# A change to a kernel

A Trainium2 kernel in raw Bass. Each change is traced through the code before it is run; then its result is given, and at the end why.

## The inputs

From the reference program:

~~~python
kernel_name = 'mk_perceiver_d2_seqx_r4_64f019'
~~~

The reference program's inputs, by name, type and shape:

~~~text
x: float32 [16, 64, 256]
ctx_1024: float32 [16, 256, 256]
mask_BxS2_ik0: int32 [16, 256]
L0_xattn_ln_l_w: float32 [256]
L0_xattn_ln_l_b: float32 [256]
L0_xattn_ln_c_w: float32 [256]
L0_xattn_ln_c_b: float32 [256]
L0_xattn_Wq: float32 [256, 1024]
L0_xattn_Wkv: float32 [256, 2048]
L0_xattn_Wo: float32 [1024, 256]
L0_xattn_bo: float32 [256]
L0_attn_wq: float32 [256, 64]
L0_attn_bq: float32 [64]
L0_attn_wqc: float32 [64, 128]
L0_attn_bqc: float32 [128]
L0_attn_wqr: float32 [256, 128]
L0_attn_bqr: float32 [128]
L0_attn_wkv: float32 [256, 64]
L0_attn_bkv: float32 [64]
L0_attn_wkr: float32 [256, 128]
L0_attn_bkr: float32 [128]
L0_attn_wkc: float32 [64, 128]
L0_attn_bkc: float32 [128]
L0_attn_wv: float32 [64, 256]
L0_attn_bv: float32 [256]
L0_attn_wo: float32 [256, 256]
L0_attn_bo: float32 [256]
L0_ffn_ln1_g: float32 [256]
L0_ffn_ln1_b: float32 [256]
L0_ffn_ln2_g: float32 [256]
L0_ffn_ln2_b: float32 [256]
L0_ffn_Wq: float32 [256, 256]
L0_ffn_Wk: float32 [256, 256]
L0_ffn_Wv: float32 [256, 256]
L0_ffn_Wo: float32 [256, 256]
L0_ffn_Wg: float32 [256, 8]
L0_ffn_W1: float32 [8, 256, 1024]
L0_ffn_b1: float32 [8, 1024]
L0_ffn_W2: float32 [8, 1024, 256]
L0_ffn_b2: float32 [8, 256]
L1_xattn_Wq: float32 [256, 256]
L1_xattn_bq: float32 [256]
L1_xattn_Wk: float32 [256, 256]
L1_xattn_bk: float32 [256]
L1_xattn_Wv: float32 [256, 256]
L1_xattn_bv: float32 [256]
L1_xattn_Wo: float32 [256, 256]
L1_xattn_bo: float32 [256]
L1_attn_W_Q: float32 [256, 256]
L1_attn_W_K: float32 [256, 256]
L1_attn_W_V: float32 [256, 256]
L1_attn_W_O: float32 [256, 256]
L1_ffn_k0: bool [512, 1024]
L1_ffn_k1: bool [1024, 1024]
L1_ffn_k2: bool [1024, 256]
L1_ffn_s0: float32 []
L1_ffn_s1: float32 []
L1_ffn_s2: float32 []
~~~

## The kernel

This version passes the check below. Parts that the changes do not touch are left out, as marked.

~~~python
from contextlib import ExitStack
import numpy as np
import concourse.bass as bass
from concourse import mybir
F32 = mybir.dt.float32
F32R = mybir.dt.float32r
BF16 = mybir.dt.bfloat16
U8 = mybir.dt.uint8
U32 = mybir.dt.uint32
I32 = mybir.dt.int32
ALU = mybir.AluOpType
ACT = mybir.ActivationFunctionType
AX_X = mybir.AxisListType.X
P = 128
B, N, D, S = 16, 64, 256, 256
T = B * N // P
KD = D // P
H = 16
INNER = 1024
VW = 66
XVW = 18
E, F = 8, 1024
# ... lines 23 to 28 left out
C_IDENT, C_HEAD, C_PAR, C_CAUSAL, C_COS, C_SIN, C_IOTA, C_ROW0 = np.cumsum([0, 128, 8, 2, 64, 128, 128, 8])
C_ALL = C_ROW0 + 128
# ... lines 31 to 36 left out
def build(nc, a, out):
    with ExitStack() as ctx:
# ... lines 39 to 47 left out
        ps = ctx.enter_context(nc.psum_tensor("ps", [P, 8, 512], F32))
        x = sb("x_res", [P, T, D])
        cst = sb("cst", [P, C_ALL])
        col = sb("col", [P, COL_ALL])
        rows = sb("rows", [P, 3, D])
        ident = cst[:, C_IDENT:C_IDENT + P]
        identb = sb("identb", [P, P], BF16)
        causalb = sb("causalb", [P, N], BF16)
        one_row = sb("one_row", [P, P], BF16)
        pick_row = sb("pick_row", [P, 2, P], BF16)
# ... lines 58 to 60 left out
        exp_next = sb("exp_next", [P, 1])
        row_is = sb("row_is", [P, 8])
# ... lines 63 to 117 left out
        before = sb("before", [P, P], BF16)
        ones = sb("ones", [P, P], BF16)
# ... lines 120 to 124 left out
        class X0:
            cin = sb("x0cin", [P, 2, 4, D])
            cn = sb("x0cn", [P, 4, D])
            lat = sb("x0lat", [P, D])
# ... lines 129 to 143 left out
            wv_lo = nc.alloc_sbuf_tensor_at("x0wv_lo", [P, KD, INNER], F32R, offset=at[0])
            wv = sb("x0wv", [P, KD, INNER])
            wv_hi = sb("x0wv_hi", [P, KD, INNER], F32R)
# ... lines 147 to 150 left out
        class SB:
            hT = sb("sa_hT", [P, KD, P])
# ... lines 153 to 202 left out
        class X1:
            cin = nc.alloc_sbuf_tensor_at("x1cin", [P, 2, 4, D], F32, offset=u_at)
            cT_hi, cT_lo = (nc.alloc_sbuf_tensor_at("x1cT_" + n, [P, KD, 512], F32R, offset=mark1 + o) for n, o in (("hi", 0), ("lo", 4 * D * 4)))
            w_hi, w_lo = (nc.alloc_sbuf_tensor_at("x1w_" + n, [P, KD, 2, D], F32R, offset=mark1 + 8 * KD * F + o) for n, o in (("hi", 0), ("lo", 4 * D * 4)))
# ... lines 207 to 226 left out
        ld = {k: sem("ld_" + k) for k in ("x", "rest", "const", "x0q", "x0k", "x0v", "x0o", "mla", "sq0", "sq1", "xw", "pad", "wg", "b2", "zero")}
# ... lines 228 to 235 left out
        setup = sem("setup")
        pool_setup = sem("pool_setup")
        ln_stats, ln_aggr, ln_eps, ln_rstd = (sem(k) for k in ("ln_stats", "ln_aggr", "ln_eps", "ln_rstd"))
        ln_done = sem("ln_done")
# ... lines 240 to 262 left out
        def ln_apply(dve, srcs, dsts, idx):
# ... lines 264 to 266 left out
            last.then_inc(ln_done, 1)
# ... lines 268 to 270 left out
        for _t in range(LEAD, T):
# ... lines 272 to 282 left out
        def routed(span, n):
            return span == 0 and n < 2 * T and is_ffn(n)
        ROWS = {(k, _t): n * T + _t for k, n in (("mla", 0), ("mlp", 5)) for _t in range(T)}
# ... lines 286 to 292 stand in the diff
        for _n in range(-2, 2 * T + 2):
            _order += [_n + 3] * (_n + 3 < 2 * T) + [("moe", _n - 2)] * (is_ffn(_n - 2) and _n - 2 < 2 * T)
        ROW_APPLIED = {k: i + 1 for i, k in enumerate(_order)}
        ROW_APPLIED.update({2 * T + _t: 4 * T + _t + 1 for _t in range(T)})
# ... lines 297 to 338 left out
            def wait_emptied(self, eng, t, k):
                eng.wait_ge(*self.emptied[self.at[t, k]])
            def wait_filled(self, eng, t, k):
                eng.wait_ge(self.fill, self.at[t, k] + 1)
            def wait_free(self, pe, t, k):
                n = self.at[t, k] - len(self.banks)
                if n >= 0:
                    pe.wait_ge(*self.emptied[n])
        class SA:
            fill = sem("sa_fill")
# ... lines 349 to 361 left out
            exp = sem("sa_exp")
# ... lines 363 to 365 left out
        class C0:
            fill, by_act, by_dve = SA.fill, SA.by_act, SA.by_dve
            A_hi = sem("c0_A_hi")
            w_hi = sem("c0_w_hi")
            w_lo = sem("c0_w_lo")
            cT_hi = sem("c0_cT_hi")
            cT_lo = sem("c0_cT_lo")
            ones = sem("c0_ones")
            scores = sem("c0_scores")
            exp = sem("c0_exp")
            clip = sem("c0_clip")
            pv = sem("c0_pv")
            rinv = sem("c0_rinv")
# ... lines 379 to 388 stand in the diff
                FILLS += [(("x0", t + 1), k) for k in ("q0", "q1", "A00", "A01")] + [(("x0", t), "T0")]
                FILLS += [(("x0", t + 1), k) for k in ("A10", "A11", "v0", "A20", "A21")] + [(("x0", t), "T1")]
                FILLS += [(("x0", t + 1), k) for k in ("v1", "A30", "A31")] + [(("x0", t), "y")]
            else:
# ... lines 393 to 406 stand in the diff
            for _n in range(_lo - (0 if _lo else 1), _hi + (1 if _lo else 4)):
                def _at(m, *kinds):
                    return [(m, k) for k in kinds if _lo <= m < _hi]
                def _routed(m, k):
                    return [(m, k)] if routed(_lo, m) else []
                def _ff(kind, *which):
                    return [(("ff", t), kind) for t in which] if _lo else []
# ... lines 414 to 434 left out
        def wait_emptied(eng, t, k):
            RS.wait_emptied(eng, ("x0", t), k)
        def wait_filled(eng, t, k):
            RS.wait_filled(eng, ("x0", t), k)
        def wait_bank(pe, t, k):
            RS.wait_free(pe, ("x0", t), k)
        S_BANK, PV_BANK = (4, 5), 6
        def pe_x0(pe):
# ... lines 443 to 455 stand in the diff
                    last = nc.tensor.transpose(dst[:, i * P:i * P + P], g.lat[:, i * P:i * P + P], ident)
                last.then_inc(C0.fill, 1)
            def fill_q(t, i):
                if i == 0:
                    if t == 0:
                        pe.wait_ge(ld["x0q"], 16)
                    wait_emptied(pe, t, "lat")
# ... lines 463 to 469 left out
                last.then_inc(C0.fill, 1)
            def fill_K(i):
                if i == 0:
                    pe.wait_ge(ld["x0k"], 16)
                wait_bank(pe, 0, f"K{i}")
# ... lines 475 to 479 left out
                last.then_inc(C0.fill, 1)
            def fill_A(t, gr):
                pg, kc = divmod(gr, KD)
                if gr == 0:
                    if t == 0:
                        wait_emptied(pe, 0, "K2")
                        wait_emptied(pe, 0, "K3")
                    wait_emptied(pe, t, "q0")
# ... lines 488 to 498 left out
            def fill_v(t, i):
                tok, half = i // 2, i % 2
# ... lines 501 to 526 left out
            def values(t, pg):
# ... lines 528 to 531 left out
                if pg == 0:
                    if t == 0:
                        pe.wait_ge(C0.ones, 1)
# ... lines 535 to 542 left out
                last.then_inc(C0.pv, 1)
            def fill_T(t, pg):
# ... lines 545 to 549 left out
                last.then_inc(C0.fill, 1)
            def fill_y(t):
                if t == 0:
                    pe.wait_ge(ld["x0o"], 16)
                wait_emptied(pe, t, "T0")
                wait_emptied(pe, t, "T1")
                wait_bank(pe, t, "y")
                for k in range(8):
                    last = nc.tensor.matmul(bank_of(t, "y")[:, 0:D], g.attT[:, k, :], g.wo[:, k, :], start=(k == 0), stop=(k == 7))
# ... lines 559 to 575 stand in the diff
                    fill_cT(t + 1, 0)
                    fill_cT(t + 1, 1)
                    fill_lat(t + 1)
                for i in range(4, 8):
                    fill_v(t, i)
# ... lines 581 to 597 left out
        def act_x0(act):
            g = X0
            def cT(t):
                wait_filled(act, t, "cT0")
                nc.scalar.activation(g.cT[:, 0, :], bank_of(t, "cT0"), ACT.Identity, bias=vec("ln_c_b", 0), scale=vec("ln_c_w", 0)).then_inc(C0.by_act, 1)
            def lat(t):
                wait_filled(act, t, "lat")
# ... lines 605 to 608 left out
            def q(t):
                wait_filled(act, t, "q0")
                nc.scalar.activation(g.qT[:, 0:4, :], bank_of(t, "q0"), ACT.Copy).then_inc(C0.by_act, 1)
            def K(i):
                wait_filled(act, 0, f"K{i}")
                nc.scalar.activation(g.wkT[:, 2 * i:2 * i + 2, :], bank_of(0, f"K{i}"), ACT.Copy).then_inc(C0.by_act, 1)
            def A_upper(t, gr):
                pg, kc = divmod(gr, KD)
                for par in range(2):
                    wait_filled(act, t, f"A{gr}{par}")
                    nc.scalar.activation(g.A_hi[:, kc, :, pg, par, :, :].rearrange("p b j n -> p j b n"),
                                         bank_of(t, f"A{gr}{par}").rearrange("p (j b n) -> p j b n", j=4, b=2), ACT.Copy).then_inc(C0.A_hi, 1)
            def v(t, i):
                wait_filled(act, t, f"v{i}")
                nc.scalar.activation(g.v[:, i // 2, 0:8, 0:64], bank_of(t, f"v{i}").rearrange("p (h d) -> p h d", h=8), ACT.Copy).then_inc(C0.by_act, 1)
            def exp(t, u):
                act.wait_ge(C0.scores, 8 * t + u + 1)
                nc.scalar.activation(g.pT[:, u, :], ps[:, S_BANK[u % 2], :], ACT.Exp, scale=64.0 ** -0.5).then_inc(C0.exp, 1)
# ... lines 627 to 646 stand in the diff
                exp(t, 2)
                exp(t, 3)
                if nxt:
                    cT(t + 1)
                    lat(t + 1)
# ... lines 652 to 657 left out
                if nxt:
# ... lines 659 to 661 left out
                    A_upper(t + 1, 1)
                    v(t + 1, 0)
                    A_upper(t + 1, 2)
# ... lines 665 to 670 stand in the diff
            for b in range(2):
                nc.vector.tensor_copy(causalTb[64 * b:64 * b + 64, :], tri[64 * b:64 * b + 64, 64 * b:64 * b + 64])
                for hf in range(2):
                    one = row_is[:, 2 * b + hf:2 * b + hf + 1], row_is[:, 4 + 2 * b + hf:5 + 2 * b + hf]
                    last = nc.vector.tensor_tensor(pick_neg[:, hf, 64 * b:64 * b + 64], one[0].broadcast_to((P, N)), one[1].broadcast_to((P, N)), ALU.add)
            last.then_inc(SA.tables, 1)
        def dve_x0(dve):
            g = X0
            def norm(t, part):
# ... lines 680 to 687 left out
                elif part == 2:
                    if t > 0:
                        wait_filled(dve, t - 1, "lat")
                    ln_apply(dve, srcs, dsts, 2 * t)
                    dve.wait_ge(ln_done, 2 * t + 1)
                    ln_statistics(dve, [g.lat[:, :]], 2 * t + 1)
                else:
                    ln_apply(dve, [g.lat[:, :]], [g.lat[:, :]], 2 * t + 1)
# ... lines 696 to 701 stand in the diff
                dve.wait_ge(C0.cT_hi, t + 1)
                nc.vector.tensor_tensor(g.cT_lo[t % 2][:, :, :], g.cT[:, :, :], g.cT_hi[t % 2][:, :, :].bitcast(F32), ALU.subtract).then_inc(C0.cT_lo, 1)
            def q(t):
                wait_filled(dve, t, "q1")
                nc.vector.tensor_copy(g.qT[:, 4:8, :], bank_of(t, "q1")).then_inc(C0.by_dve, 1)
            def K(i):
                wait_filled(dve, 0, f"K{i}")
                nc.vector.tensor_copy(g.wkT[:, 2 * i:2 * i + 2, :], bank_of(0, f"K{i}")).then_inc(C0.by_dve, 1)
            def A_lower(t, gr):
                pg, kc = divmod(gr, KD)
                for par in range(2):
                    dve.wait_ge(C0.A_hi, 8 * t + 2 * gr + par + 1)
                    nc.vector.tensor_tensor(g.A_lo[:, kc, :, pg, par, :, :].rearrange("p b j n -> p j b n"),
                                            bank_of(t, f"A{gr}{par}").rearrange("p (j b n) -> p j b n", j=4, b=2),
                                            g.A_hi[:, kc, :, pg, par, :, :].rearrange("p b j n -> p j b n").bitcast(F32), ALU.subtract).then_inc(C0.by_dve, 1)
            def v(t, i):
                wait_filled(dve, t, f"v{i}")
                nc.vector.tensor_copy(g.v[:, i // 2, 8:16, 0:64], bank_of(t, f"v{i}").rearrange("p (h d) -> p h d", h=8)).then_inc(C0.by_dve, 1)
            def attend(t, pg):
                n = 2 * t + pg
                dve.wait_ge(C0.pv, n + 1)
                pv = ps[:, PV_BANK:PV_BANK + 2, 0:4 * VW].rearrange("p a (j d) -> p a j d", j=4)
                nc.vector.reciprocal(g.rinv[:, :, :], pv[:, :, :, 64]).then_inc(C0.rinv, 1)
                dve.wait_ge(C0.rinv, n + 1)
                nc.vector.tensor_tensor(g.att[:, 4 * pg:4 * pg + 4, :].rearrange("p j (a d) -> p a j d", a=2), pv[:, :, :, 0:64],
                                        g.rinv[:, :, :].rearrange("p a (j o) -> p a j o", o=1).broadcast_to((P, 2, 4, 64)), ALU.mult).then_inc(C0.att, 1)
# ... lines 728 to 730 left out
            def residual(t):
                xt = x[:, t, :]
                wait_filled(dve, t, "y")
                nc.vector.tensor_tensor(xt, bank_of(t, "y")[:, 0:D], xt, ALU.add).then_inc(C0.by_dve, 1)
                wait_emptied(dve, t, "y")
                nc.vector.tensor_tensor(xt, xt, rows[:, 0, :], ALU.add).then_inc(C0.x_done, 1)
# ... lines 737 to 766 stand in the diff
                if more:
                    norm(t + 2, 2)
                v(t, 7)
                if more:
                    norm(t + 2, 3)
                attend(t, 0)
# ... lines 773 to 785 left out
        def pool_x0(pool):
            g = X0
            low, high = float(np.exp(np.float32(-11.0))), float(np.exp(np.float32(11.0)))
            def clip(t, u):
                pool.wait_ge(C0.exp, 8 * t + u + 1)
# ... lines 791 to 795 left out
            nc.gpsimd.memset(ones[:, :], 1.0).then_inc(pool_setup, 1)
            pool.wait_ge(pool_setup, 6)
            nc.gpsimd.affine_select(before[:, :], ones[:, :], [[1, P]], ALU.is_ge, 0.0, base=-1, channel_multiplier=-1).then_inc(pool_setup, 1)
# ... lines 799 to 806 left out
        class C1:
            fill, by_act, by_dve = SA.fill, SA.by_act, SA.by_dve
            w_hi = sem("c1_w_hi")
            w_lo = sem("c1_w_lo")
            ones = sem("c1_ones")
# ... lines 812 to 817 left out
            exp = sem("c1_exp")
            rinv = sem("c1_rinv")
# ... lines 820 to 824 left out
            def wait_emptied(eng, t, k):
                RS.wait_emptied(eng, ("x1", t), k)
            def wait_filled(eng, t, k):
                RS.wait_filled(eng, ("x1", t), k)
            def wait_free(pe, t, k):
                RS.wait_free(pe, ("x1", t), k)
        Q1 = ps[:, 4:8, :]
        def pe_x1(pe):
# ... lines 833 to 844 left out
                    last = nc.tensor.transpose(R1.bank(t, "lat")[:, i * P:i * P + P], h[:, i * P:i * P + P], ident)
# ... lines 846 to 867 left out
            def fill_v(t, i):
                R1.wait_free(pe, t, f"v{i}")
                for j in range(2):
                    tok = 2 * i + j
                    for k in range(KD):
                        for n, (m, w) in enumerate(((g.cT_hi, g.w_hi), (g.cT_hi, g.w_lo), (g.cT_lo, g.w_hi))):
                            last = nc.tensor.matmul(R1.bank(t, f"v{i}")[:, j * D:j * D + D], m[:, k, tok * P:tok * P + P], w[:, k, 1, :],
                                                    start=(k == 0 and n == 0), stop=(k == KD - 1 and n == 2))
                last.then_inc(C1.fill, 1)
# ... lines 877 to 883 left out
            def scores(t, b):
                quad_free(t, b, False)
                if b == 0:
                    R1.wait_emptied(pe, t, "q")
                    R1.wait_emptied(pe, t, "k0")
                    R1.wait_emptied(pe, t, "k1")
# ... lines 890 to 900 left out
            def fill_neg(t, b):
                pe.wait_ge(C1.neg, 2 * t + b + 1)
                R1.wait_free(pe, t, f"neg{b}")
                nc.tensor.transpose(R1.bank(t, f"neg{b}")[:, 0:N].bitcast(BF16), g.neg[b][:, :, :].rearrange("p r c -> p (r c)"), identb[:, :]).then_inc(C1.fill, 1)
            def exponents(t, b):
                R1.wait_emptied(pe, t, f"neg{b}")
                quad_free(t, b, True)
                for kt in range(2):
                    keys = slice(b * S + kt * P, b * S + kt * P + P)
                    for hf in range(2):
                        at0 = (2 * kt + hf) * P
                        for r in range(4):
                            nc.tensor.matmul(Q1[:, r, at0:at0 + P], pick_row[32 * r:32 * r + 32, hf, :], g.negT[b][32 * r:32 * r + 32, :],
                                             start=True, stop=False, skip_group_check=True)
                        for r in range(4):
                            last = nc.tensor.matmul(Q1[:, r, at0:at0 + P], g.kT[t % 2][32 * r:32 * r + 32, hf, keys],
# ... lines 917 to 937 stand in the diff
                for i in range(KD):
                    last = nc.tensor.transpose(R1.bank(t, "T")[:, i * P:i * P + P], g.att[:, i * P:i * P + P], ident)
                last.then_inc(C1.fill, 1)
            def fill_y(t):
                R1.wait_emptied(pe, t, "T")
                R1.wait_free(pe, t, "y")
                for k in range(KD):
                    last = nc.tensor.matmul(R1.bank(t, "y")[:, 0:D], g.attT[:, k, :], xw[:, k, 3, :], start=(k == 0), stop=(k == KD - 1))
                last.then_inc(C1.fill, 1)
            def tiles():
                fill_k(0, 0)
                fill_k(0, 1)
                fill_v(0, 0)
                fill_v(0, 1)
                fill_lat(0)
                fill_q(0)
                for t in range(T - 1):
# ... lines 955 to 975 stand in the diff
                return scores, fill_pv, fill_neg, fill_T, exponents, fill_y
            return fill_cT, tiles
        def act_x1(act):
            g = X1
            def cT_upper(t, i):
                R1.wait_filled(act, t, f"cT{i}")
                if t > 0:
                    R1.wait_filled(act, t - 1, "v1")
                nc.scalar.activation(g.cT_hi[:, i, :], R1.bank(t, f"cT{i}"), ACT.Copy).then_inc(C1.cT_hi, 1)
            def lat(t):
                R1.wait_filled(act, t, "lat")
                nc.scalar.activation(g.latT[:, :, :], R1.bank(t, "lat")[:, 0:D], ACT.Copy).then_inc(C1.by_act, 1)
            def k(t):
                R1.wait_filled(act, t, "k0")
                nc.scalar.activation(g.kT[t % 2][:, 0, :], R1.bank(t, "k0"), ACT.Identity, bias=vec("xbk", 0)).then_inc(C1.by_act, 1)
            def v(t):
                R1.wait_filled(act, t, "v0")
                nc.scalar.activation(g.v[t % 2][:, 0:2, :, 0:16], R1.bank(t, "v0").rearrange("p (k h d) -> p k h d", k=2, d=16), ACT.Copy).then_inc(C1.by_act, 1)
            def neg(t, b):
                R1.wait_filled(act, t, f"neg{b}")
                nc.scalar.activation(g.negT[b][:, :], R1.bank(t, f"neg{b}")[:, 0:N].bitcast(BF16), ACT.Copy).then_inc(C1.by_act, 1)
            def exps(t, b):
                act.wait_ge(C1.e_ps, 2 * t + b + 1)
                if t > 0:
                    R1.wait_filled(act, t - 1, "pv")
                for kt in range(2):
                    nc.scalar.activation(g.pT[:, b, kt, :, :, :].rearrange("p r f n -> p r (f n)"), Q1[:, :, kt * S:kt * S + S], ACT.Exp,
                                         bias=maskT[:, 2 * t + b, kt:kt + 1], scale=0.25).then_inc(C1.exp, 1)
# ... lines 1004 to 1026 left out
        def dve_x1(dve):
# ... lines 1028 to 1031 left out
            def norm(t):
                if t > 0:
                    R1.wait_filled(dve, t - 1, "lat")
                row_apply(dve, t, x[:, t, :], [h[:, :]], "x1")
            def q(t):
                R1.wait_filled(dve, t, "q")
                if t > 1:
                    dve.wait_ge(C1.e_ps, 2 * (t - 1))
                for i in range(KD):
                    for par in range(2):
                        last = nc.vector.tensor_scalar(g.qbd[t % 2][:, i, :, par, :], R1.bank(t, "q")[:, i * P:i * P + P].rearrange("p (b n) -> p b n", b=2),
                                                       vec("xbq", i), par_of[:, par:par + 1], ALU.add, ALU.mult)
                last.then_inc(C1.by_dve, 1)
            def k(t):
                R1.wait_filled(dve, t, "k1")
                nc.vector.tensor_scalar(g.kT[t % 2][:, 1, :], R1.bank(t, "k1"), vec("xbk", 1), None, ALU.add).then_inc(C1.by_dve, 1)
            def v(t):
                R1.wait_filled(dve, t, "v1")
                nc.vector.tensor_copy(g.v[t % 2][:, 2:4, :, 0:16], R1.bank(t, "v1").rearrange("p (k h d) -> p k h d", k=2, d=16)).then_inc(C1.by_dve, 1)
            def maximum(t, b):
# ... lines 1052 to 1059 left out
                nc.vector.scalar_tensor_tensor(g.neg[b][:, :, 2:4], g.max[:, b, :, :], -1.0, g.neg[b][:, :, 0:2], ALU.mult, ALU.subtract).then_inc(C1.neg, 1)
            def attend(t):
                R1.wait_filled(dve, t, "pv")
                if t > 0:
                    R1.wait_filled(dve, t - 1, "T")
                pv = R1.bank(t, "pv")[:, 0:H * XVW].rearrange("p (h d) -> p h d", h=H)
                nc.vector.reciprocal(g.rinv[:, :], pv[:, :, 16]).then_inc(C1.rinv, 1)
                dve.wait_ge(C1.rinv, t + 1)
                nc.vector.tensor_tensor(g.att[:, :].rearrange("p (h d) -> p h d", h=H), pv[:, :, 0:16],
                                        g.rinv[:, :].rearrange("p (h o) -> p h o", o=1).broadcast_to((P, H, 16)), ALU.mult).then_inc(C1.by_dve, 1)
            def residual(t):
# ... lines 1071 to 1080 left out
            def tiles():
# ... lines 1082 to 1085 left out
                last.then_inc(C1.ones, 1)
# ... lines 1087 to 1089 left out
                norm(0)
                q(0)
                combine(1)
# ... lines 1093 to 1110 stand in the diff
        def pool_x1(pool):
            for t in range(4):
                moe_collect(pool, t)
            for phase, t in X1_ROWS:
                row_rstd(pool, t, X1_ROWS[phase, t] % 2, phase, X1_ROWS[phase, t])
                if phase == "x1" and t + 4 < T:
                    moe_collect(pool, t + 4)
        y_at = ctx_views(a["ctx_1024"])
        def pe_self(pe, span, last):
# ... lines 1120 to 1123 left out
            def fill_hT(n):
                pe.wait_ge(rn_done, ROW_APPLIED[n])
                RS.wait_free(pe, n, "hT")
                for k in range(KD):
                    last = nc.tensor.transpose(RS.bank(n, "hT")[:, k * P:k * P + P], h[:, k * P:k * P + P], ident)
                last.then_inc(SA.fill, 1)
            def fill_lat(n):
                RS.wait_emptied(pe, n, "hT")
                RS.wait_free(pe, n, "lat")
                for k in range(KD):
                    last = nc.tensor.matmul(RS.bank(n, "lat")[:, 0:P], w_mla[:, k, 0:P], g.hT[:, k, :], start=(k == 0), stop=(k == 1))
                last.then_inc(SA.fill, 1)
            def fill_rope(n):
# ... lines 1137 to 1141 left out
                last.then_inc(SA.fill, 1)
# ... lines 1143 to 1148 left out
            def fill_qk(n, what):
# ... lines 1150 to 1157 left out
            def fill_v(n):
                RS.wait_free(pe, n, "v")
                if ITEMS[n][0] == "mla":
                    last = nc.tensor.matmul(RS.bank(n, "v")[:, 0:D], g.cqkvT[:, :], w_mlac[:, 2 * P:2 * P + D], start=True, stop=True)
                else:
                    for k in range(KD):
                        last = nc.tensor.matmul(RS.bank(n, "v")[:, 0:D], g.hT[:, k, :], square(n)[:, k, 2, :], start=(k == 0), stop=(k == 1))
                last.then_inc(SA.fill, 1)
# ... lines 1166 to 1218 left out
            def fill_pv(n, hf):
# ... lines 1220 to 1223 left out
                for hd in range(8 * hf, 8 * hf + 8):
                    r, par = hd // 2 % 4, hd % 2
# ... lines 1226 to 1228 left out
                        last = nc.tensor.matmul(RS.bank(n, "pv")[rows_b, hd * XVW:hd * XVW + XVW], g.pT[rows_b, r, at_p:at_p + N], g.v[n % 3][rows_b, hd, :],
                                                start=True, stop=True, skip_group_check=True)
# ... lines 1231 to 1236 left out
                    last = nc.tensor.transpose(RS.bank(n, "T")[:, k * P:k * P + P], g.att[:, k * P:k * P + P], ident)
                last.then_inc(SA.fill, 1)
            def fill_y(n):
                RS.wait_emptied(pe, n, "T")
                RS.wait_free(pe, n, "y")
                for k in range(KD):
                    w = w_mlao[:, k, :] if ITEMS[n][0] == "mla" else square(n)[:, k, 3, :]
                    last = nc.tensor.matmul(RS.bank(n, "y")[:, 0:D], g.attT[:, k, :], w, start=(k == 0), stop=(k == 1))
                last.then_inc(SA.fill, 1)
# ... lines 1246 to 1251 left out
            def fill_router(n):
# ... lines 1253 to 1256 left out
                last.then_inc(SA.fill, 1)
            def fill_rank(n):
# ... lines 1259 to 1265 left out
                nc.tensor.matmul(dst[:, E:2 * E], ones[:, :], picked_to[:, t, :], start=True, stop=True, skip_group_check=True).then_inc(SA.fill, 1)
            pe.wait_ge(SA.ready, span + 1)
            if span == 0:
# ... lines 1269 to 1280 left out
                fill_v(lo)
                x0_T(T - 1, 1)
                fill_hT(lo + 1)
                x0_y(T - 1)
            else:
# ... lines 1286 to 1311 stand in the diff
                here, ahead, front, back = lo <= n < hi, lo <= n + 1 < hi, n + 2 < hi, lo <= n - 1 < hi
                if here:
                    fill_neg(n)
# ... lines 1315 to 1384 left out
        def act_self(act, span, last):
            lo, hi = SPANS[span]
            g = SB
            def hT(n):
# ... lines 1389 to 1396 left out
            def lat(n):
# ... lines 1398 to 1411 left out
            def q(n):
                RS.wait_filled(act, n, "q")
                for par in range(2):
                    last = nc.scalar.activation(g.qbd[n % 3][:, :, :, par, :], RS.bank(n, "q")[:, 0:D].rearrange("p (k b n) -> p k b n", k=2, b=2), ACT.Copy,
                                                scale=par_of[:, par:par + 1])
                last.then_inc(SA.by_act, 1)
            def v(n):
                RS.wait_filled(act, n, "v")
                nc.scalar.activation(g.v[n % 3][:, :, 0:16], RS.bank(n, "v")[:, 0:D].rearrange("p (h d) -> p h d", h=H), ACT.Copy).then_inc(SA.by_act, 1)
# ... lines 1421 to 1448 left out
            else:
# ... lines 1450 to 1456 left out
                x1_neg(t, 1)
                x1_exps(t, 0)
                v(lo)
# ... lines 1460 to 1467 stand in the diff
                if here:
                    neg(n)
                if span == 1 and n > hi - 3:
# ... lines 1471 to 1505 left out
        def dve_self(dve, span, last):
            lo, hi = SPANS[span]
            g = SB
            def norm(n):
                stage, t = ITEMS[n]
                if n > lo:
                    RS.wait_filled(dve, n - 1, "hT")
                row_apply(dve, t, x[:, t, :], [u[:, t, :], h[:, :]] if stage == "ffn" else [h[:, :]], stage)
# ... lines 1514 to 1522 left out
            def v(n):
                RS.wait_filled(dve, n, "v")
                nc.vector.tensor_copy(g.v[n % 3][:, :, 0:16], RS.bank(n, "v")[:, 0:D].rearrange("p (h d) -> p h d", h=H)).then_inc(SA.by_dve, 1)
            def k(n):
                RS.wait_filled(dve, n, "k")
                nc.vector.tensor_copy(g.kT[n % 3][:, :, :], RS.bank(n, "k")[:, 0:D].rearrange("p (k n) -> p k n", k=KD)).then_inc(SA.by_dve, 1)
# ... lines 1529 to 1537 left out
            def attend(n):
# ... lines 1539 to 1541 left out
                pv = RS.bank(n, "pv")[:, 0:H * XVW].rearrange("p (h d) -> p h d", h=H)
                nc.vector.reciprocal(g.rinv[:, :], pv[:, :, 16]).then_inc(SA.rinv, 1)
                dve.wait_ge(SA.rinv, n + 1)
                nc.vector.tensor_tensor(g.att[:, :].rearrange("p (h d) -> p h d", h=H), pv[:, :, 0:16],
                                        g.rinv[:, :].rearrange("p (h o) -> p h o", o=1).broadcast_to((P, H, 16)), ALU.mult).then_inc(SA.by_dve, 1)
            def residual(n):
# ... lines 1548 to 1563 left out
            if span == 1:
                R1.wait_filled(dve, T - 1, "lat")
            norm(lo)
            dve.wait_ge(SA.ready, span + 1)
            if span == 0:
# ... lines 1569 to 1572 left out
                norm(lo + 1)
                x0_attT(T - 1)
                x0_residual(T - 1)
            else:
                dve_ff_start(dve)
# ... lines 1578 to 1587 stand in the diff
                maximum(lo)
                norm(lo + 2)
                x1_residual(t)
# ... lines 1591 to 1677 left out
        class MO:
# ... lines 1679 to 1685 left out
            exp = sem("mo_exp")
# ... lines 1687 to 1691 left out
            w_hi = sem("mo_w_hi")
# ... lines 1693 to 1711 left out
        for _t in range(T):
# ... lines 1713 to 2345 left out
        def _(act):
            act.wait_ge(ld["const"], 32)
# ... lines 2348 to 2350 left out
            act_moe(act, x1_cT)
            x1 = x1_tiles()
            act_self(act, 1, x1)
# ... lines 2354 to 2368 stand in the diff
            dve_moe(dve, x1_cT)
            x1 = x1_tiles()
            dve_self(dve, 1, x1)
            dve_ff(dve)
        @block.tensor
        def _(pe):
            pe.wait_ge(ld["const"], 32)
            x0 = pe_x0(pe)
# ... lines 2377 to 2379 left out
            x1 = x1_tiles()
# ... lines 2381 to 2384 left out
def _tables(i):
    p = np.arange(P)
    cst = np.zeros((P, C_ALL), np.float32)
# ... lines 2388 to 2397 left out
    half = lambda v: np.concatenate([v[64:], v[:64]])
# ... lines 2399 to 2426 left out
~~~

## The check

Each version is built for the chip and then run in the instruction-level simulator with its race detector on. The run must end, and the outputs must be finite and agree with the reference within bounds. A version can fail by a data race, a semaphore race, a deadlock, NaN or inf, wrong values, a read of memory that it has not written, or a refusal by the build. The simulator fills memory that was never written with NaN and refuses most reads of bytes that still belong to an earlier tile.

## Change 1, to the kernel above

~~~diff
--- before.py
+++ after.py
@@ -286,7 +286,7 @@
         ROWS.update({(NEXT[k], _t): T + n for n, (k, _t) in enumerate(ITEMS[:2 * T])})
         _order = [("x1", 0), ("x1", 1)]
         for _t in range(T):
-            _order += [("x1", _t + 2)] * (_t + 2 < T) + [("attn", _t - 1)] * (_t > 0)
+            _order += [("attn", _t - 1)] * (_t > 0) + [("x1", _t + 2)] * (_t + 2 < T)
         X1_ROWS = {k: 3 * T + n for n, k in enumerate(_order + [("attn", T - 1)])}
         ROWS.update(X1_ROWS)
         _order = [0]
@@ -379,10 +379,10 @@
             att = sem("c0_att")
             y_add = sem("c0_y_add")
             x_done = sem("c0_x_done")
-        FILLS = [(("x0", 0), k) for k in ("cT0", "cT1", "lat", "q0", "q1") + tuple(f"K{i}" for i in range(4)) + tuple(f"A{g}{par}" for g in range(4) for par in range(2))]
+        FILLS = [(("x0", 0), k) for k in ("cT0", "cT1", "K0", "K1", "lat", "K2", "K3", "q0", "q1", "v0", "A00", "A01", "A10", "A11", "v1", "A20", "A21", "A30", "A31")]
         for t in range(T):
             nxt = t + 1 < T
-            FILLS += [(("x0", t), f"v{i}") for i in range(2 * (t > 0), 4)]
+            FILLS += [(("x0", t), f"v{i}") for i in range(2, 4)]
             FILLS += [(("x0", t + 1), k) for k in ("cT0", "cT1", "lat") if nxt]
             FILLS += [(("x0", t), f"v{i}") for i in range(4, 8)]
             if nxt:
@@ -393,14 +393,13 @@
                 FILLS += [(0, "hT"), (("x0", t), "T0"), (0, "lat"), (0, "rope"), (0, "qkc"), (0, "v"), (("x0", t), "T1"), (1, "hT"), (("x0", t), "y")]
         X1_FILLS = [(("x1", 0), k) for k in ("cT0", "cT1", "k0", "k1", "v0", "v1", "lat", "q")]
         for t in range(T - 1):
-            X1_FILLS += [(("x1", t - 1), "pv")] * (t > 0) + [(("x1", t + 1), "cT0"), (("x1", t + 1), "cT1"), (("x1", t), "neg0")]
-            X1_FILLS += [(("x1", t - 1), "T")] * (t > 0) + [(("x1", t + 1), "lat"), (("x1", t + 1), "k0"), (("x1", t), "neg1")]
-            X1_FILLS += [(("x1", t + 1), "k1"), (("x1", t + 1), "q")] + [(("x1", t - 1), "y")] * (t > 0)
-            X1_FILLS += [(("x1", t + 1), "v0"), (("x1", t + 1), "v1")]
+            X1_FILLS += [(("x1", t + 1), "cT0"), (("x1", t + 1), "cT1")] + [(("x1", t - 1), "pv")] * (t > 0) + [(("x1", t), "neg0")]
+            X1_FILLS += [(("x1", t - 1), "T")] * (t > 0) + [(("x1", t + 1), "lat"), (("x1", t + 1), "k0")] + [(("x1", t - 1), "y")] * (t > 0)
+            X1_FILLS += [(("x1", t), "neg1"), (("x1", t + 1), "k1"), (("x1", t + 1), "q"), (("x1", t + 1), "v0"), (("x1", t + 1), "v1")]
         _lo = 2 * T
-        X1_FILLS += [(("x1", T - 2), "pv"), (_lo, "hT"), (("x1", T - 1), "neg0"), (("x1", T - 2), "T"), (_lo, "k"), (_lo, "q"), (("x1", T - 1), "neg1"),
-                     (_lo, "v"), (_lo + 1, "hT"), (("x1", T - 2), "y"), (_lo + 1, "k"), (_lo + 1, "q"), (("x1", T - 1), "pv"), (("x1", T - 1), "T"),
-                     (_lo + 1, "v"), (("x1", T - 1), "y"), (_lo + 2, "hT")]
+        X1_FILLS += [(_lo, "hT"), (_lo, "k"), (("x1", T - 2), "pv"), (("x1", T - 1), "neg0"), (("x1", T - 2), "T"), (_lo, "q"), (("x1", T - 2), "y"),
+                     (("x1", T - 1), "neg1"), (_lo, "v"), (_lo + 1, "hT"), (_lo + 1, "k"), (_lo + 1, "q"), (_lo + 1, "v"), (("x1", T - 1), "pv"),
+                     (("x1", T - 1), "T"), (("x1", T - 1), "y"), (_lo + 2, "hT")]
         for _lo, _hi in SPANS:
             if _lo:
                 FILLS += X1_FILLS
@@ -443,13 +442,14 @@
             g = X0
             def fill_cT(t, i):
                 if i == 0:
-                    pe.wait_ge(ln_done, 2 * t + 2)
+                    pe.wait_ge(ln_done, 2 * t + 1)
                 wait_bank(pe, t, f"cT{i}")
                 dst = bank_of(t, f"cT{i}")
                 for tok in range(4):
                     last = nc.tensor.transpose(dst[:, tok * P:tok * P + P], g.cn[:, tok, i * P:i * P + P], ident)
                 last.then_inc(C0.fill, 1)
             def fill_lat(t):
+                pe.wait_ge(ln_done, 2 * t + 2)
                 wait_bank(pe, t, "lat")
                 dst = bank_of(t, "lat")
                 for i in range(KD):
@@ -559,17 +559,23 @@
                 last.then_inc(C0.fill, 1)
             fill_cT(0, 0)
             fill_cT(0, 1)
+            fill_K(0)
+            fill_K(1)
             fill_lat(0)
+            fill_K(2)
+            fill_K(3)
             fill_q(0, 0)
             fill_q(0, 1)
-            for i in range(4):
-                fill_K(i)
-            for gr in range(4):
-                fill_A(0, gr)
+            fill_v(0, 0)
+            fill_A(0, 0)
+            fill_A(0, 1)
+            fill_v(0, 1)
+            fill_A(0, 2)
+            fill_A(0, 3)
             for t in range(T):
                 nxt = t + 1 < T
                 for i in range(4):
-                    if t == 0 or i > 1:
+                    if i > 1:
                         fill_v(t, i)
                     scores(t, i)
                 if nxt:
@@ -627,20 +633,20 @@
             def attT(t):
                 wait_filled(act, t, "T0")
                 nc.scalar.activation(g.attT[:, 0:4, :], bank_of(t, "T0"), ACT.Copy).then_inc(C0.by_act, 1)
+            nc.scalar.activation(exp_next[:, :], cst[:, 0:1], ACT.Exp)
             cT(0)
+            K(0)
             lat(0)
-            q(0)
-            K(0)
             K(2)
             act.wait_ge(ld["x0v"], 16)
+            for i in range(KD):
+                nc.scalar.activation(g.wv_hi[:, i, :], g.wv[:, i, :], ACT.Copy).then_inc(C0.w_hi, 1)
+            q(0)
+            v(0, 0)
             for gr in range(4):
                 A_upper(0, gr)
-                if gr < KD:
-                    nc.scalar.activation(g.wv_hi[:, gr, :], g.wv[:, gr, :], ACT.Copy).then_inc(C0.w_hi, 1)
             for t in range(T):
                 nxt = t + 1 < T
-                if t == 0:
-                    v(t, 0)
                 exp(t, 0)
                 exp(t, 1)
                 v(t, 2)
@@ -665,6 +671,13 @@
                     A_upper(t + 1, 3)
             return attT
         def self_tables(dve):
+            nc.vector.tensor_copy(identb[:, :], ident).then_inc(setup, 1)
+            nc.vector.tensor_copy(causalb[:, :], cst[:, C_CAUSAL:C_CAUSAL + N]).then_inc(setup, 1)
+            nc.vector.tensor_reduce(row_is[:, :], ident.rearrange("p (r c) -> p c r", c=32)[:, 0:8, :], AX_X, ALU.add).then_inc(setup, 1)
+            dve.wait_ge(setup, 3)
+            nc.vector.tensor_copy(one_row[:, :], row_is[:, 0:1].broadcast_to((P, P)))
+            for i in range(2):
+                nc.vector.tensor_tensor(pick_row[:, i, :], row_is[:, i:i + 1].broadcast_to((P, P)), row_is[:, 2 + i:3 + i].broadcast_to((P, P)), ALU.add)
             route_start(dve)
             dve.wait_ge(SA.tri, 1)
             nc.vector.tensor_scalar(bqc_par[:, :], par_of, vec("bqc"), None, ALU.mult).then_inc(SA.tables, 1)
@@ -696,6 +709,7 @@
             def cT(t):
                 wait_filled(dve, t, "cT1")
                 nc.vector.tensor_scalar(g.cT[:, 1, :], bank_of(t, "cT1"), vec("ln_c_w", 1), vec("ln_c_b", 1), ALU.mult, ALU.add).then_inc(C0.by_dve, 1)
+            def cT_split(t):
                 wait_emptied(dve, t, "cT0")
                 wait_emptied(dve, t, "cT1")
                 nc.vector.tensor_copy(g.cT_hi[t % 2][:, :, :], g.cT[:, :, :]).then_inc(C0.cT_hi, 1)
@@ -737,30 +751,37 @@
                 dve.wait_ge(C0.x_done, t + 1)
                 row_statistics(dve, xt, t % 2, ROW_BASE["mla"] + t)
             dve.sem_inc(rn_rstd, 2)
-            for part in range(4):
-                norm(0, part)
-            nc.vector.memset(g.v[:, :, :, 64:VW], 1.0).then_inc(C0.ones, 1)
+            norm(0, 0)
+            dve.wait_ge(ld["x"], 16)
+            norm(0, 1)
+            norm(0, 2)
+            dve.wait_ge(ld["const"], 32)
+            norm(0, 3)
             cT(0)
-            q(0)
             K(1)
             K(3)
-            for gr in range(4):
-                A_lower(0, gr)
-                if gr < KD:
-                    dve.wait_ge(C0.w_hi, gr + 1)
-                    nc.vector.tensor_tensor(g.wv_lo[:, gr, :], g.wv[:, gr, :], g.wv_hi[:, gr, :].bitcast(F32), ALU.subtract).then_inc(C0.w_lo, 1)
+            cT_split(0)
+            nc.vector.memset(g.v[:, :, :, 64:VW], 1.0).then_inc(C0.ones, 1)
+            for i in range(KD):
+                dve.wait_ge(C0.w_hi, i + 1)
+                nc.vector.tensor_tensor(g.wv_lo[:, i, :], g.wv[:, i, :], g.wv_hi[:, i, :].bitcast(F32), ALU.subtract).then_inc(C0.w_lo, 1)
+            q(0)
+            A_lower(0, 0)
+            A_lower(0, 1)
+            v(0, 1)
+            A_lower(0, 2)
+            A_lower(0, 3)
             for part in range(4):
                 norm(1, part)
             dve.wait_ge(ld["rest"], 32)
             for t in range(T):
                 nxt, more = t + 1 < T, t + 2 < T
-                if t == 0:
-                    v(t, 1)
                 if more:
                     norm(t + 2, 0)
                 v(t, 3)
                 if nxt:
                     cT(t + 1)
+                    cT_split(t + 1)
                 if more:
                     norm(t + 2, 1)
                 v(t, 5)
@@ -917,21 +938,23 @@
                                                     g.qbd[t % 2][32 * r:32 * r + 32, hf, b, :, :].rearrange("p a n -> p (a n)"),
                                                     start=False, stop=True, skip_group_check=True)
                 last.then_inc(C1.e_ps, 1)
-            def fill_pv(t):
-                pe.wait_ge(C1.exp, 4 * t + 4)
-                if t == 0:
-                    pe.wait_ge(C1.ones, 1)
-                R1.wait_emptied(pe, t, "v0")
-                R1.wait_emptied(pe, t, "v1")
-                R1.wait_free(pe, t, "pv")
-                for hd in range(H):
+            def fill_pv(t, half):
+                if half == 0:
+                    pe.wait_ge(C1.exp, 4 * t + 4)
+                    if t == 0:
+                        pe.wait_ge(C1.ones, 1)
+                    R1.wait_emptied(pe, t, "v0")
+                    R1.wait_emptied(pe, t, "v1")
+                    R1.wait_free(pe, t, "pv")
+                for hd in range(8 * half, 8 * half + 8):
                     hf, r, par = hd // 8, hd // 2 % 4, hd % 2
                     for kt in range(2):
                         for b in range(2):
                             last = nc.tensor.matmul(R1.bank(t, "pv")[64 * b:64 * b + 64, hd * XVW:hd * XVW + XVW],
                                                     g.pT[:, b, kt, r, hf, par * N:par * N + N], g.v[t % 2][:, 2 * b + kt, hd, :],
                                                     start=(kt == 0), stop=(kt == 1), skip_group_check=True)
-                last.then_inc(C1.fill, 1)
+                if half == 1:
+                    last.then_inc(C1.fill, 1)
             def fill_T(t):
                 R1.wait_emptied(pe, t, "pv")
                 R1.wait_free(pe, t, "T")
@@ -955,21 +978,23 @@
                     old = t > 0
                     scores(t, 0)
                     if old:
-                        fill_pv(t - 1)
+                        fill_pv(t - 1, 0)
                     fill_cT(t + 1, 0)
                     fill_cT(t + 1, 1)
+                    if old:
+                        fill_pv(t - 1, 1)
                     scores(t, 1)
                     fill_neg(t, 0)
                     if old:
                         fill_T(t - 1)
                     fill_lat(t + 1)
                     fill_k(t + 1, 0)
+                    if old:
+                        fill_y(t - 1)
                     fill_neg(t, 1)
                     exponents(t, 0)
                     fill_k(t + 1, 1)
                     fill_q(t + 1)
-                    if old:
-                        fill_y(t - 1)
                     exponents(t, 1)
                     fill_v(t + 1, 0)
                     fill_v(t + 1, 1)
@@ -1093,18 +1118,18 @@
                 dve.wait_ge(C1.ones, 1)
                 for t in range(T - 1):
                     maximum(t, 0)
-                    if t > 0:
-                        attend(t - 1)
                     norm(t + 1)
                     cT_lower(t + 1, 0)
                     cT_lower(t + 1, 1)
+                    if t > 0:
+                        attend(t - 1)
                     maximum(t, 1)
+                    if t > 0:
+                        residual(t - 1)
                     if t + 2 < T:
                         combine(t + 2)
                     k(t + 1)
                     q(t + 1)
-                    if t > 0:
-                        residual(t - 1)
                     v(t + 1)
                 return maximum, attend, residual
             return cT_lower, tiles
@@ -1286,26 +1311,28 @@
                 pe.wait_ge(ld["sq1"], 64)
                 x1_scores, x1_pv, x1_neg, x1_T, x1_exponents, x1_y = last
                 t = T - 1
+                fill_hT(lo)
                 x1_scores(t, 0)
-                x1_pv(t - 1)
-                fill_hT(lo)
+                x1_pv(t - 1, 0)
+                fill_qk(lo, "k")
+                x1_pv(t - 1, 1)
                 x1_scores(t, 1)
                 x1_neg(t, 0)
                 x1_T(t - 1)
-                fill_qk(lo, "k")
                 fill_qk(lo, "q")
+                x1_y(t - 1)
                 x1_neg(t, 1)
                 x1_exponents(t, 0)
                 fill_v(lo)
                 fill_hT(lo + 1)
-                x1_y(t - 1)
+                fill_qk(lo + 1, "k")
                 x1_exponents(t, 1)
-                fill_qk(lo + 1, "k")
                 fill_qk(lo + 1, "q")
-                x1_pv(t)
+                x1_pv(t, 0)
+                fill_v(lo + 1)
+                x1_pv(t, 1)
                 scores(lo)
                 x1_T(t)
-                fill_v(lo + 1)
                 x1_y(t)
                 fill_hT(lo + 2)
             for n in range(lo - (1, 0)[span], hi + (4, 1)[span]):
@@ -1460,8 +1487,8 @@
                 hT(lo + 1)
                 x1_exps(t, 1)
                 q(lo + 1)
+                v(lo + 1)
                 x1_attT(t)
-                v(lo + 1)
                 hT(lo + 2)
             for n in range(lo - (1, 0)[span], hi + (2, 1)[span]):
                 here, front, back = lo <= n < hi, n + 2 < hi, lo <= n - 1 < hi
@@ -1578,10 +1605,10 @@
                 x1_maximum, x1_attend, x1_residual = last
                 t = T - 1
                 x1_maximum(t, 0)
+                k(lo)
                 x1_attend(t - 1)
                 x1_maximum(t, 1)
                 norm(lo + 1)
-                k(lo)
                 x1_residual(t - 1)
                 k(lo + 1)
                 x1_attend(t)
@@ -2354,15 +2381,6 @@
             act_ff(act)
         @block.vector
         def _(dve):
-            dve.wait_ge(ld["const"], 32)
-            dve.wait_ge(ld["x"], 16)
-            nc.vector.tensor_copy(identb[:, :], ident).then_inc(setup, 1)
-            nc.vector.tensor_copy(causalb[:, :], cst[:, C_CAUSAL:C_CAUSAL + N]).then_inc(setup, 1)
-            nc.vector.tensor_reduce(row_is[:, :], ident.rearrange("p (r c) -> p c r", c=32)[:, 0:8, :], AX_X, ALU.add).then_inc(setup, 1)
-            dve.wait_ge(setup, 3)
-            nc.vector.tensor_copy(one_row[:, :], row_is[:, 0:1].broadcast_to((P, P)))
-            for i in range(2):
-                nc.vector.tensor_tensor(pick_row[:, i, :], row_is[:, i:i + 1].broadcast_to((P, P)), row_is[:, 2 + i:3 + i].broadcast_to((P, P)), ALU.add)
             x0 = dve_x0(dve)
             dve_self(dve, 0, x0)
             x1_cT, x1_tiles = dve_x1(dve)
~~~

### Trace

1. The hunks, in order.
   - `_order` of `X1_ROWS`: attn(t-1) goes before x1(t+2).
   - `FILLS` start: new order, with v0 and v1 of tile 0 placed among the A fills.
   - `X1_FILLS`: pv moves after cT, y before neg1, and the tail is reordered.
   - PE x0: `fill_cT` waits `ln_done` 2t+1 and `fill_lat` waits 2t+2; the start order is new.
   - ACT x0: a dummy Exp into `exp_next`; `wv_hi` is written before q(0); v(0,0) comes before A.
   - DVE x0: setup copies move into `self_tables`; `cT_split` is separated; the load waits are spread; `wv_lo` comes before q(0).
   - PE x1: `fill_pv` is in two halves and y is earlier. DVE x1: attend is later, residual earlier.
   - Span 1 entry: PE, ACT and DVE orders change. The DVE block loses its preamble.

2. Do the x0 ring indices match PE issue order? The new list is cT0=0, cT1=1, K0=2, K1=3, lat=4, K2=5, K3=6, q0=7, q1=8, v0=9, A00=10, A01=11, A10=12, A11=13, v1=14, A20=15 to A31=18. PE issues cT0, cT1, K0, K1, lat, K2, K3, q0, q1, v0, A(0), A(1), v1, A(2), A(3). They match, so `C0.fill` counts agree.

3. Do the evacuation counts match? ACT increments `by_act` for cT0, K0, lat, K2, q0, v0, and the list filtered to ACT kinds gives the same. DVE increments `by_dve` for cT1, K1, K3, q1, A00, A01, A10, A11, v1, A20 to A31, again the list order. Later tiles use `range(2, 4)`, the old value for t>0, with v0 and v1 of t+1 already placed after A11 and T1.

4. Can the start deadlock? S and PV take banks 4 to 7, so the ring has four. lat(4) waits cT0, K2 waits cT1, K3 waits K0, q0 waits K1, q1 waits lat, v0 waits K2, A00 waits K3, A01 waits q0, A10 waits q1, A11 waits v0, v1 waits A00, A31 waits v1. v0 also consumes split weights and cT: DVE does K(3), `cT_split(0)`, then `wv_lo` behind `w_hi` 1 and 2. ACT makes those after K(2), with no need of q. DVE reaches them before q(0), so v0 does not wait on a later DVE action. No cycle.

5. Is `cn` ready at `ln_done >= 2t+1`? `ln_apply(dve, srcs, dsts, 2 * t)` increments to 2t+1 and the lat apply to 2t+2. `norm(1, 2)` waits tile 0's "lat" fill before overwriting `cn`; PE matmuls complete in program order by the Trainium skill (TensorE page), and cT0 and cT1 precede lat. Closed.

6. Could `wv_lo` overwrite something still read? It lies at `offset=at[0]`, which the next printed line gives to `wv` (the body of `sb` is left out). It is now written after K(3), so all K fills have ended, but q fills may still be running. Before, it followed A_lower(0,0), after all q fills. If the bytes belonged to the q weights this would race, but the printed line after it gives them to `wv`.

7. Who needs the setup tables? `identb`, `causalb`, `one_row` and `pick_row` serve the self-attention and x1 paths; the x0 transposes use the fp32 `ident`. `self_tables` copies them, waits `setup` 3 before reading `row_is`, then writes `pick_neg` with `SA.tables`. That later increment on the FIFO Vector queue also covers `pick_row`. Const now is waited before norm(0,3), ahead of `vec` in cT(0), and x before norm(0,1). What `norm(0,0)` reads is left out; by its name and the waits it is the context statistics.

8. Is the dummy Exp legal? `cst[:, 0:1]` is covered by ACT's `ld["const"]` wait; its output is [P,1] fp32 in `exp_next`, which no printed line reads.

9. x1 ring, middle trip. Order: cT0=n, cT1=n+1, pv=n+2, neg0=n+3, T=n+4, lat=n+5, k0=n+6, y=n+7, neg1=n+8, k1=n+9, q=n+10, v0=n+11, v1=n+12. PE issues pv half 0, cT0, cT1, pv half 1; only half 1 increments, so the fill order is cT0, cT1, pv. Does half 0 touch an occupied bank? `wait_free` is in half 0 and waits n-2, the v0 of the previous trip; the cT fills use two other banks. The columns of hd 0..7 and 8..15 are disjoint, and each kt pair stays adjacent, so the `start` bit clearing breaks no open sum.

10. Evacuators. DVE new order: cT_lower twice, attend (pv), residual (y), k1, q, v1: same as the list. ACT kinds in the list stay neg0, T, lat, k0, neg1, v0, as before, fitting its unchanged code. Waits: T on cT0, lat on cT1, k0 on pv, y on neg0, neg1 on T, v0 on y. y's residual comes after maximum(t,1), whose scores PE issued before, so v0 is reachable.

11. Rows. DVE at t=1 now does residual(0), then combine(3); `_order` gives attn 0, x1 3. At t=0 it is combine(2), as in the list. The last ones, attn 6 and attn 7, follow in span 1. Pool walks the same dict; collect(t+4) follows x1 t, so combine(t+2) finds its rows collected earlier. No loop.

12. Span 1 entry. List: hT, k, pv(T-2), neg0, T, q, y, neg1, v, hT+1, k+1, q+1, v+1, pv(T-1), T, y, hT+2. PE increments in this order, half 1 of pv(T-2) after k and half 1 of pv(T-1) after v(lo+1). ACT: v(lo), hT(lo+1), q(lo+1), v(lo+1), attT, hT(lo+2), equal. DVE: k(lo), attend, residual, k(lo+1), attend, equal.

13. Cycles there? k(lo+1) waits y(T-2), freed by residual after maximum(t,1) and norm(lo+1); both have predecessors already issued on PE. exponents(t,1) after it needs no later step. v(lo+1) waits v(lo), freed by ACT after exps(t,0), whose exponents were issued earlier. pv(T-1) waits hT(lo+1), freed on ACT before exps(t,1). `fill_v(lo+1)` reads `hT` before ACT's hT(lo+2), which follows PE's later fill.

14. Weighing. All printed orders, counts and ring waits agree after the change. The riskiest new access is the early half of pv in its bank, closed by `R1.wait_free(pe, t, "pv")` inside half 0. The residual doubt is the hidden consumers of `setup`. The forecast is a pass.

Verdict before the run: it passes the check (chance of passing: 77 in 100).

### Result

The version passed the check.

## Why change 1 passed

A near version failed with a data race:

~~~text
PsumBankConflict: PSUM bank conflict (core 0): DVE READ(ps) and the earlier PE WRITE(ps) both use PSUM bank 0, partitions 0-31, and nothing orders them: the earlier instruction is PE instruction #6692 and engine DVE is only synchronized with PE instructions through #6687.
Prior Instruction I-14101 :  PE Matmult out=[dt.float32@ps_set+162:[[4096, 64], [1, 18]]] in=[dt.float32@x1v1_220_set+162:[[1152, 128], [1, 18]], dt.float32@x1pT_229_set+192:[[4096, 128], [1, 64]]] start_tensor_calc=True stop_tensor_calc=False tile_size=(128, 64) tile_position=(0, 0) 
[cut]
~~~

From that version to this one (the hunks that bear on the fault; 11 others are left out):

~~~diff
--- before.py
+++ after.py
@@ -399,5 +399,5 @@
         _lo = 2 * T
         X1_FILLS += [(_lo, "hT"), (_lo, "k"), (("x1", T - 2), "pv"), (("x1", T - 1), "neg0"), (("x1", T - 2), "T"), (_lo, "q"), (("x1", T - 2), "y"),
-                     (("x1", T - 1), "neg1"), (_lo, "v"), (_lo + 1, "hT"), (_lo + 1, "k"), (_lo + 1, "q"), (("x1", T - 1), "pv"), (_lo + 1, "v"),
+                     (("x1", T - 1), "neg1"), (_lo, "v"), (_lo + 1, "hT"), (_lo + 1, "k"), (_lo + 1, "q"), (_lo + 1, "v"), (("x1", T - 1), "pv"),
                      (("x1", T - 1), "T"), (("x1", T - 1), "y"), (_lo + 2, "hT")]
         for _lo, _hi in SPANS:
~~~

The rule comes from the code: `R1.wait_filled` waits for `self.at[t, k] + 1` on one shared fill count, so `X1_FILLS` must list fills in the order in which PE increments. The delicate place is the span 1 entry. PE issues `x1_pv(t, 0)`, `fill_v(lo + 1)`, `x1_pv(t, 1)`, and only `if half == 1:` increments for pv. The increment for v(lo+1) therefore comes first. The list agrees: `(_lo + 1, "v"), (("x1", T - 1), "pv")`.

The near version had the same PE calls but listed pv before v. The v increment then met DVE's wait for pv, and `attend` could read while half 1 was still being written. The message fits exactly. Column offset 162 is 9*18, head 9, which is in half 1. `stop_tensor_calc=False` and partitions from 0 mean kt 0, b 0. `x1v1` is the odd buffer, as for t = T-1 = 7. Half 1 issues four matmuls for head 8 and then this one, so #6692 is the fifth, and synchronization through #6687 ends at the last matmul before half 1, that of `fill_v(lo + 1)`. The message does not name the DVE instruction; the reciprocal in `attend` is likely. With the list in increment order, DVE's wait covers the last pv matmul.

The trace in hindsight. The forecast was right. Step 12 decided it: it set the list beside the PE calls and placed half 1 of pv(T-1) after v(lo+1), which is the very point where the near version broke. Step 14 named the early half and `wait_free` as riskiest, while the near run broke on the late half and the fill count.

Step 9 is false in "each kt pair stays adjacent": the b loop is inside kt, so the other b's matmul lies between. The two write partitions 0-63 and 64-127, different quadrants, so no sum is cleared.

Step 7 rested on what `norm(0, 0)` reads and on hidden readers of the tables. The pass settles these for the check; on a chip they are not run.

To carry over. When a fill's increment is moved to the second half of a split fill and another fill is issued between the halves, compare the order list with the order of the increments, not of the first matmuls, for every such place, the hand-written entry section included.
